# A change to a kernel

A Trainium2 kernel in raw Bass. Each change is traced through the code before it is run; then its result is given, and at the end why.

## The inputs

From the reference program:

~~~python
kernel_name = 'mk_cond_seq_d4_seqx_r4_55b397'
~~~

The reference program's inputs, by name, type and shape:

~~~text
x: float32 [2, 1024, 256]
cond_256: float32 [2, 64]
L0_cond_attn_gamma_w: float32 [256, 64]
L0_cond_attn_beta_w: float32 [256, 64]
L0_cond_W_q: float32 [256, 256]
L0_cond_W_k: float32 [256, 256]
L0_cond_W_v: float32 [256, 256]
L0_cond_W_o: float32 [256, 256]
L0_cond_attn_alpha_w: float32 [256, 64]
L0_cond_ffn_gamma_w: float32 [256, 64]
L0_cond_ffn_beta_w: float32 [256, 64]
L0_cond_gate_w: float32 [1024, 256]
L0_cond_hidden_w: float32 [1024, 256]
L0_cond_out_w: float32 [256, 1024]
L0_cond_out_b: float32 [256]
L0_cond_ffn_alpha_w: float32 [256, 64]
L1_cond_weight: float32 [256]
L1_cond_bias: float32 [256]
L1_cond_lin_w: float32 [256, 64]
L1_cond_lin_b: float32 [256]
L2_cond_norm_w: float32 [256, 64]
L2_cond_up_w: float32 [2048, 256]
L2_cond_down_w: float32 [256, 1024]
L3_cond_Wd: float32 [128, 256]
L3_cond_bd: float32 [128]
L3_cond_Wu: float32 [256, 128]
L3_cond_bu: float32 [256]
L3_cond_Wdd: float32 [32768, 64]
L3_cond_bdd: float32 [32768]
L3_cond_Wdu: float32 [32768, 64]
L3_cond_bdu: float32 [32768]
~~~

## The kernel

This version passes the check below. Parts that the changes do not touch are left out, as marked.

~~~python
from contextlib import ExitStack
import concourse.bass as bass
from concourse import mybir
F32 = mybir.dt.float32
F32R = mybir.dt.float32r
BF16 = mybir.dt.bfloat16
ALU = mybir.AluOpType
ACT = mybir.ActivationFunctionType
AX = mybir.AxisListType
B, S, D = 2, 1024, 256
T = B * S
P = 128
KD = D // P
CH = 512
NCH = T // CH
HEADS, HD = 16, 16
JH = 4
NQ = HEADS // JH
QUADS = B * NQ
NCOND = 64
HID = 1024
NJ = HID // P
BN = 128
KT = S // P
# ... lines 25 to 30 left out
UCOLS = (2 * KD * HID + NJ * D) // QUADS
HGROUPS = 16
GW = 4 * CH
MAGIC = 12582912.0
# ... lines 35 to 77 stand in the diff
    with ctx:
        origin = -(-nc.sbuf_base // 32) * 32
        cursor = [origin]
        def place(name, shape, dtype):
            size = 2 if dtype == BF16 else 4
            for n in shape[1:]:
                size *= n
            at = cursor[0]
            cursor[0] += -(-size // 32) * 32
            assert cursor[0] <= nc.sbuf_usable_end, (name, cursor[0])
            return nc.alloc_sbuf_tensor_at(name, list(shape), dtype, offset=at)
        def sem(name):
            return ctx.enter_context(nc.semaphore(name))
        x_t = place("x_t", [P, KD, T], F32)
# ... lines 92 to 94 left out
        vecs = place("vecs", [P, 6, KD], F32)
        cv = place("cv", [P, 8, KD, B], F32)
# ... lines 97 to 111 left out
        ffn_hi = place("ffn_hi", [P, QUADS * UCOLS], F32R)
        ffn_lo = place("ffn_lo", [P, QUADS * UCOLS], F32R)
# ... lines 114 to 138 left out
        q_st = place("q_st", [P, RING, JH * S], BF16)
        k_st = place("k_st", [P, RING, JH * S], BF16)
# ... lines 141 to 156 left out
        bdu_raw = place("bdu_raw", [P, D], F32)
        cursor[0] = phase_at
        o_c = place("o_c", [P, KD, CH], F32)
        l_c = place("l_c", [P, KD, CH], F32)
# ... lines 161 to 183 stand in the diff
        dnf = place("dnf", [P, CH], F32)
        dn_hi = place("dn_hi", [P, CH], F32R)
        dn_lo = place("dn_lo", [P, CH], F32R)
        osb = place("osb", [P, 2, CH], F32)
        ps = ctx.enter_context(nc.psum_tensor("ps", [P, 8, CH], F32))
        d_qk = nc.dram_tensor("d_qk", (2, 3, QUADS, JH * HD, S), BF16).ap()
        d_o = nc.dram_tensor("d_o", (QUADS, JH * HD, S), F32).ap()
        d_l = nc.dram_tensor("d_l", (QUADS, JH * HD, S), F32).ap()
        d_hyp = nc.dram_tensor("d_hyp", (2 * B, HGROUPS * GW), F32).ap()
        def cs(c):
            return slice(c * CH, (c + 1) * CH)
        def three(pe, dst, pairs, start=True, stop=True):
            n = len(pairs)
            for i, (w_hi, w_lo, x_hi, x_lo) in enumerate(pairs):
                nc.tensor.matmul(dst, w_hi, x_hi, start=start and i == 0, stop=False)
                nc.tensor.matmul(dst, w_lo, x_hi, start=False, stop=False)
                last = nc.tensor.matmul(dst, w_hi, x_lo, start=False, stop=stop and i == n - 1)
            return last
        x_loaded = [sem(f"x_loaded{c}") for c in range(NCH)]
# ... lines 203 to 217 left out
        with nc.Block() as block:
            @block.sync
            def _(sp):
                x_v = x_in.rearrange("(k p) t -> p k t", p=P)
                sp.dma_start(x_t[:, :, cs(0)], x_v[:, :, cs(0)]).then_inc(x_loaded[0], 16)
                sp.dma_start(condw[:], condw_in).then_inc(cond_loaded, 16)
                sp.dma_start(cond[:], cond_in).then_inc(cond_loaded, 16)
                sp.dma_start(vecs[:], vecs_in).then_inc(vecs_loaded, 16)
                sp.dma_start(w1_raw[:], w1_in).then_inc(w1_loaded, 16)
                for c in range(1, NCH):
                    sp.dma_start(x_t[:, :, cs(c)], x_v[:, :, cs(c)]).then_inc(x_loaded[c], 16)
# ... lines 229 to 231 left out
                for c in range(NCH):
                    for m in range(4):
                        sp.wait_ge(qk_lo, 4 * c + m + 1)
                        quad = (c // 2) * NQ + 2 * (m % 2)
                        dst = d_qk[m // 2, :, quad:quad + 2, :, (c % 2) * CH:(c % 2 + 1) * CH]
                        sp.dma_start(dst.rearrange("a i r t -> (i r) a t"),
                                     parts[:, c % 2, m, :, :]).then_inc(parts_stored[c % 2], 16)
                for par in range(2):
                    sp.wait_ge(parts_stored[par], 16 * 4 * NCH // 2)
# ... lines 241 to 267 left out
            def _(act):
                def square(c):
                    act.wait_ge(x_loaded[c], 16)
                    if c >= 2:
                        act.wait_ge(sqs1_done, c - 1)
                    nc.scalar.activation(sq1[:, c % 2], x_t[:, :, cs(c)],
                                         ACT.Square).then_inc(sq1_done, 1)
# ... lines 275 to 277 left out
                nc.scalar.copy(w1_hi[:], w1_raw[:]).then_inc(w_hi_done, 1)
                nc.scalar.copy(wo_hi[:], wo_raw[:]).then_inc(w_hi_done, 1)
                act.wait_ge(const_set, 3)
                act.wait_ge(cv_done, 1)
                for c in range(NCH):
# ... lines 283 to 288 left out
                    for k in range(KD):
                        b = c // 2
                        nc.scalar.activation(h_hi[:, k, cs(c)], xn1[:, c % 2, k, :], ACT.Identity,
                                             bias=cv[:, AB, k, b:b + 1],
                                             scale=cv[:, AG, k, b:b + 1]).then_inc(h_hi_done, 1)
                    if c + 2 < NCH:
                        square(c + 2)
                def mid(c, m):
                    act.wait_ge(rem_done, 4 * c + m + 1)
                    nc.scalar.copy(parts[:, c % 2, m, 1, :], rem[:, m, :]).then_inc(qk_mid, 1)
                for c in range(NCH):
                    if c >= 2:
                        act.wait_ge(parts_stored[c % 2], 64)
                    for m in range(4):
                        act.wait_ge(qk_ready, 4 * c + m + 1)
                        nc.scalar.copy(parts[:, c % 2, m, 0, :], ps[:, m, :]).then_inc(qk_hi, 1)
# ... lines 305 to 308 left out
                for k in range(KD):
                    nc.scalar.activation(tar[:, k, :], cv[:, LIN, k, :], ACT.Tanh,
                                         bias=vecs[:, V_LINB, k:k + 1]).then_inc(tar_done, 1)
            @block.vector
            def _(dve):
                def sum_squares(c):
                    dve.wait_ge(sq1_done, c + 1)
                    if c >= 2:
                        dve.wait_ge(stat1_ready, c - 1)
                    nc.vector.tensor_tensor(sqs1[:, c % 2], sq1[:, c % 2, 0], sq1[:, c % 2, 1],
                                            ALU.add).then_inc(sqs1_done, 1)
                sum_squares(0)
                dve.wait_ge(cond_ready, 1)
                nc.vector.tensor_copy(cv[:].rearrange("p m k b -> p (m k b)"),
                                      ps[:, 7, 0:8 * KD * B]).then_inc(cv_done, 1)
                dve.wait_ge(cv_done, 1)
                sum_squares(1)
                for c in range(NCH):
                    b = c // 2
                    dve.wait_ge(std1_done, c + 1)
                    nc.vector.reciprocal(rstd1[:, c % 2], std1[:, c % 2]).then_inc(rstd1_done, 1)
# ... lines 330 to 400 left out
            def _(pe):
                pe.wait_ge(cond_loaded, 32)
                for m in range(8):
                    for k in range(KD):
                        col = (m * KD + k) * B
                        last = nc.tensor.matmul(ps[:, 7, col:col + B],
# ... lines 407 to 415 left out
                for c in range(NCH):
# ... lines 417 to 427 left out
                    for t in range(CH // P):
# ... lines 429 to 431 left out
                        last = three(pe, ps[:, 4 + t // 2, (t % 2) * D:(t % 2 + 1) * D], [
# ... lines 433 to 461 left out
        ST_BANK, AV_BANK, HYP_BANK, MAX_BANK = 0, 4, 5, 6
# ... lines 463 to 468 left out
        with nc.Block() as block:
            @block.sync
            def _(sp):
# ... lines 472 to 507 left out
                def store_av(i, c):
                    sp.wait_ge(av_out, 2 * i + c + 2)
                    for j in range(JH):
                        for dram, row in ((d_o, 32 * j), (d_l, 32 * j + HD)):
                            if isinstance(i, int):
                                dst = dram[i, HD * j:HD * (j + 1), cs(c)]
                            else:
                                dst = dram[bass.ds(i, 1), HD * j:HD * (j + 1), cs(c)].rearrange(
# ... lines 516 to 636 left out
            def _(dve):
# ... lines 638 to 642 left out
                def close_maxima(quad, more):
# ... lines 644 to 655 left out
                    for step, (dst, a, b) in enumerate((
# ... lines 657 to 660 left out
                        if step:
                            dve.wait_ge(neg_split, quad * 4 + step)
                        if b is None:
                            nc.vector.tensor_copy(dst, a).then_inc(neg_split, 1)
                        else:
                            nc.vector.tensor_tensor(dst, a, b, ALU.subtract).then_inc(neg_split, 1)
# ... lines 667 to 680 left out
                step = 0
# ... lines 682 to 692 left out
                for gen, _, _, hi, _ in jobs:
                    nc.vector.tensor_copy(hi, gen).then_inc(gen_step, 1)
# ... lines 695 to 699 left out
            def _(pe):
# ... lines 701 to 714 left out
                def scores(i, slot, s, pair):
                    c, kt = s // KT, s % KT
                    pe.wait_ge(exp_done, (i * STEPS + s) * 2 + (pair + 1))
                    for j in (2 * pair, 2 * pair + 1):
                        last = nc.tensor.matmul(
# ... lines 720 to 723 left out
                    last.then_inc(st_ready, 1)
                def values(i, s, half):
# ... lines 726 to 738 left out
                    for j in range(JH):
                        last = nc.tensor.matmul(ps[32 * j:32 * j + 32, AV_BANK, cols],
                                                v_aug[:, kt, j, :], probs[:, s % 2, j, cols],
                                                start=kt == 0, stop=kt == KT - 1)
                    if half == 1 or whole:
                        last.then_inc(av_done, 1)
                def generate(i, gi):
# ... lines 746 to 749 left out
                    for j in range(4):
                        last = nc.tensor.matmul(ps[32 * j:32 * j + 32, HYP_BANK, :], hyp_c[:],
                                                hyp_w[:, gi, j * CH:(j + 1) * CH],
                                                start=True, stop=True)
                    last.then_inc(hyp_ready, 1)
                def quad_products(i, tiles_of):
                    cur = i % RING
                    tiles = []
# ... lines 758 to 761 left out
                    tiles = iter(tiles)
                    for s in range(STEPS):
# ... lines 764 to 767 left out
                        for part in range(4):
# ... lines 769 to 776 left out
                            for ahead, n in [next(tiles, (0, 0))]:
# ... lines 778 to 797 left out
                quad_products(QUADS - 2, 1)
                quad_products(QUADS - 1, 0)
        steps = schedule()
        ol_loaded, linv_done, onorm_done = sem("ol_loaded"), sem("linv_done"), sem("onorm_done")
# ... lines 802 to 813 stand in the diff
        z_ready, x4_done, l1_ready = sem("z_ready"), sem("x4_done"), sem("l1_ready")
        dnf_done, dn_hi_done, dn_lo_done = sem("dnf_done"), sem("dn_hi_done"), sem("dn_lo_done")
        l2_ready, osb_done = sem("l2_ready"), sem("osb_done")
        out_stored = [sem("out_stored0"), sem("out_stored1")]
        up_hi_done, up_lo_done = sem("up_hi_done"), sem("up_lo_done")
# ... lines 819 to 829 stand in the diff
            if st[0] == "G":
                return gf_done, NJ * st[1] + st[2] + 1
            return ht_done, 2 * tile_no(st[1], st[2]) + st[3] + 1
        pair_steps = list(pair_n)
        misc = []
# ... lines 835 to 847 stand in the diff
        misc_at = {(st, f): n for n, (st, f, _) in enumerate(misc)}
        def misc_bank(st, f=0):
# ... lines 850 to 856 stand in the diff
        with nc.Block() as block:
            @block.sync
# ... lines 859 to 865 stand in the diff
                            rows = dram[b * NQ + 2 * k:b * NQ + 2 * k + 2, :, cs(half)]
                            sp.dma_start(dst[:, k, :], rows.rearrange("i r t -> (i r) t")).then_inc(
                                ol_loaded, 16)
                load_chunk(0)
                for u in range(8):
                    if u >= 2:
                        sp.wait_ge(up_lo_done, u - 1)
                    k, q = u // 4, u % 4
                    sp.dma_start(up_raw[:, u % 2], up_in[:, k, q * CH:(q + 1) * CH]).then_inc(
                        up_loaded[u % 2], 16)
                    if u == 3:
# ... lines 877 to 885 stand in the diff
                            sp.dma_start(y_v[:, f, cs(c)], osb[:, f]).then_inc(
                                out_stored[f], 16)
                for f in range(KD):
                    sp.wait_ge(out_stored[f], 16 * NCH)
            @block.gpsimd
            def _(pool):
                for u in range(8):
                    k, q = u // 4, u % 4
                    pool.wait_ge(up_loaded[u % 2], 16 * (u // 2 + 1))
                    nc.gpsimd.tensor_copy(up_hi[:, k, q * CH:(q + 1) * CH],
                                          up_raw[:, u % 2]).then_inc(up_hi_done, 1)
                    pool.wait_ge(up_hi_done, u + 1)
                    nc.gpsimd.tensor_tensor(up_lo[:, k, q * CH:(q + 1) * CH], up_raw[:, u % 2],
                                            up_hi[:, k, q * CH:(q + 1) * CH].bitcast(F32),
                                            ALU.subtract).then_inc(up_lo_done, 1)
            @block.scalar
            def _(act):
                def square(st_next):
                    n = root_n[st_next]
                    if n:
                        act.wait_ge(*sq_read(n - 1))
                    nc.scalar.activation(sq[:], x_t[:, :, cs(st_next[1])],
                                         ACT.Square).then_inc(sq_done, 1)
                def free_act_sb(st):
                    u = pair_n[st]
                    if u >= 2:
                        act.wait_ge(*pair_free(pair_steps[u - 2]))
                    return act_sb[:, u % 2], ps[:, 2 * (u % 2) + (st[0] == "U"), :]
# ... lines 914 to 951 stand in the diff
                                    scale=cv[:, FG, k, b:b + 1]).then_inc(n_hi_done, 1)
                            else:
                                nc.scalar.activation(
                                    h3_hi[:, k], xn[:, k], ACT.Identity,
                                    scale=norm_s[:, k, b:b + 1]).then_inc(n_hi_done, 1)
                    elif kind == "G":
                        n = NJ * c + st[2]
# ... lines 959 to 974 stand in the diff
                        n = 2 * tile_no(c, st[2]) + st[3]
                        dst, src = free_act_sb(st)
                        act.wait_ge(u_ready, n + 1)
                        nc.scalar.activation(dst, src, ACT.Gelu).then_inc(gelu_done, 1)
                    elif kind == "T":
                        n = tile_no(c, st[2])
# ... lines 981 to 983 left out
                        nc.scalar.copy(qt[:].rearrange("p j t -> p (j t)"),
                                       ps[:, misc_bank(st), :].bitcast(BF16)).then_inc(qt_done, 1)
                    elif kind == "D":
                        n = tile_no(c, st[2])
                        act.wait_ge(d_ready, n + 1)
                        if n >= 2:
# ... lines 990 to 1001 stand in the diff
                def sum_squares(st_next):
                    dve.wait_ge(sq_done, root_n[st_next] + 1)
# ... lines 1004 to 1063 stand in the diff
                                                        ALU.add).then_inc(hf_done, 1)
                            else:
# ... lines 1066 to 1072 stand in the diff
                            nc.vector.tensor_tensor(lo[:, k], sq[:, k], hi[:, k].bitcast(F32),
                                                    ALU.subtract).then_inc(n_lo_done, 1)
                    elif kind == "G":
# ... lines 1076 to 1094 stand in the diff
                        nc.vector.tensor_tensor(sqs[:], xc[:, 0], xc[:, 1],
                                                ALU.add).then_inc(sqs_done, 1)
                    elif kind == "U":
                        t, jj = st[2], st[3]
                        n = 2 * tile_no(c, t) + jj
                        dve.wait_ge(gelu_done, n + 1)
                        u = pair_n[st] % 2
                        nc.vector.tensor_tensor(ht[:, t % 2, cs(jj)], act_sb[:, u],
                                                ps[:, 2 * u, :], ALU.mult).then_inc(ht_done, 1)
# ... lines 1104 to 1113 stand in the diff
                        nc.vector.tensor_scalar(a[:, 1:2], a[:, 0:1], 1e-5, None,
                                                ALU.max).then_inc(q_step, 1)
                        dve.wait_ge(q_step, 7 * n + 2)
                        nc.vector.reciprocal(a[:, 2:3], a[:, 1:2]).then_inc(q_step, 1)
                        nc.vector.tensor_scalar(a[:, 3:4], a[:, 1:2], wmean[:, 1:2], 1.0 / 127.0,
                                                ALU.mult, ALU.mult).then_inc(q_step, 1)
                        dve.wait_ge(q_step, 7 * n + 3)
                        nc.vector.tensor_scalar(a[:, 0:1], a[:, 2:3], 127.0, None,
                                                ALU.mult).then_inc(q_step, 1)
                        dve.wait_ge(q_step, 7 * n + 5)
                        nc.vector.tensor_scalar(h, h, a[:, 0:1], -128.0, ALU.mult,
# ... lines 1125 to 1133 left out
                    elif kind == "Z":
                        t = st[2]
                        n = tile_no(c, t)
                        dve.wait_ge(z_ready, n + 1)
                        tok = xc[:, :, t * P:(t + 1) * P]
# ... lines 1139 to 1159 stand in the diff
                def take_misc(st, f=0):
                    n = misc_at[st, f]
                    if n >= 2:
                        pe.wait_ge(*misc[n - 2][2])
                    return ps[:, misc_bank(st, f), :]
                def take_pair(st):
                    u = pair_n[st]
                    if u >= 2:
                        pe.wait_ge(*pair_free(pair_steps[u - 2]))
                    return ps[:, 2 * (u % 2), :], ps[:, 2 * (u % 2) + 1, :]
                for st in steps:
# ... lines 1171 to 1184 stand in the diff
                                         stop=True).then_inc(stat_ready, 1)
                    elif kind == "G":
# ... lines 1187 to 1194 stand in the diff
                                at = k * 2 * HID + which * HID + j * P
                                pairs.append((ffn_hi[:, at:at + P], ffn_lo[:, at:at + P],
                                              h2_hi[:, k], h2_lo[:, k]))
                            last = three(pe, banks[which], pairs)
                        last.then_inc(g_ready, 1)
                    elif kind == "O":
                        j = st[2]
                        n = NJ * c + j
                        pe.wait_ge(g_hi_done, n + 1)
                        pe.wait_ge(g_lo_done, n + 1)
                        if c and j == 0:
                            pe.wait_ge(y_out, 2 * c)
# ... lines 1207 to 1214 stand in the diff
                        if (t, jj) == (0, 0):
                            pe.wait_ge(n_hi_done, 2 * norm_n["R", c] + 2)
                            pe.wait_ge(n_lo_done, 2 * norm_n["R", c] + 2)
                            if c == 0:
                                pe.wait_ge(up_lo_done, 8)
                        banks = take_pair(st)
                        ts = slice(t * P, (t + 1) * P)
                        for which in range(2):
                            us = slice(which * HID + jj * CH, which * HID + (jj + 1) * CH)
                            last = three(pe, banks[which], [
                                (h3_hi[:, k, ts], h3_lo[:, k, ts], up_hi[:, k, us],
                                 up_lo[:, k, us]) for k in range(KD)])
                        last.then_inc(u_ready, 1)
                    elif kind == "T":
                        n = tile_no(c, st[2])
                        dst = take_misc(st).bitcast(BF16)
                        pe.wait_ge(qb_done, n + 1)
                        for j in range(NJ):
                            last = nc.tensor.transpose(dst[:, j * P:(j + 1) * P],
                                                       qb[:, n % 2, j * P:(j + 1) * P], ident16[:])
                        last.then_inc(t_ready, 1)
                    elif kind == "D":
                        n = tile_no(c, st[2])
                        dst = take_misc(st)
                        pe.wait_ge(qt_done, n + 1)
                        for j in range(NJ):
                            last = nc.tensor.matmul(dst[:, 0:D], qt[:, j], tern[:, j],
                                                    start=j == 0, stop=j == NJ - 1)
                        last.then_inc(d_ready, 1)
                    elif kind == "Z":
                        n = tile_no(c, st[2])
                        dst = take_misc(st)
                        pe.wait_ge(y_done, n + 1)
                        for k in range(KD):
                            last = nc.tensor.transpose(dst[:, k * P:(k + 1) * P],
# ... lines 1250 to 1262 stand in the diff
                            three(pe, take_misc(st, f), [
                                (wu_hi[:, b, fs], wu_lo[:, b, fs], dn_hi[:], dn_lo[:])
                            ]).then_inc(l2_ready, 1)
def laid_out(x, cond_256, L0_cond_attn_gamma_w, L0_cond_attn_beta_w, L0_cond_W_q, L0_cond_W_k,
# ... lines 1267 to 1280 left out
    vecs = np.stack([L0_cond_out_b, L1_cond_weight, L1_cond_bias, L1_cond_lin_b, L3_cond_bu, bd])
    tiles = L0_cond_out_w.T.reshape(NJ, P, D).transpose(1, 0, 2).reshape(P, NJ * D)
    gate_hidden = halves(np.concatenate([L0_cond_gate_w.T, L0_cond_hidden_w.T], axis=1))
    wdd = L3_cond_Wdd.reshape(BN, 2, P, NCOND).transpose(1, 3, 2, 0)
    wdu = L3_cond_Wdu.reshape(D, 2, BN // 2, NCOND).transpose(1, 3, 2, 0)
    return {
        "x": x.reshape(T, D).T,
        "cond": cond_256.T,
# ... lines 1289 to 1303 left out
def kernel(**inputs):
# ... lines 1305 to 1309 left out
    for name, a in laid_out(**{k: np.asarray(v) for k, v in inputs.items()}).items():
        a = np.ascontiguousarray(a)
        arrays[f"in_{name}"] = a
        args.append(nc.dram_tensor(f"in_{name}", a.shape, mybir.dt.from_np(a.dtype),
# ... lines 1314 to 1318 left out
~~~

## The check

Each version is built for the chip and then run in the instruction-level simulator with its race detector on. The run must end, and the outputs must be finite and agree with the reference within bounds. A version can fail by a data race, a semaphore race, a deadlock, NaN or inf, wrong values, a read of memory that it has not written, or a refusal by the build. The simulator fills memory that was never written with NaN and refuses most reads of bytes that still belong to an earlier tile.

## Change 1, to the kernel above

~~~diff
--- before.py
+++ after.py
@@ -35,43 +35,64 @@
 AG, AB, AA, FG, FB, FA, NRM, LIN = range(8)
 V_OUTB, V_W, V_B, V_LINB, V_BU, V_BD = range(6)
 Q_PARTS, K_PARTS = (0, 1, 2, 0, 1, 0), (0, 0, 0, 1, 1, 2)
+def pieces(c, groups):
+    return [[(kind, c) for kind in group.split()] for group in groups.split(",")]
+def normalise(c):
+    return pieces(c, "N1,N2,N3,W W1,W2,W3,S S1,S2,S3,S4")
+def layer_norm(c):
+    return pieces(c, "M2,M3,V V1,V2,V3,V4,R R1,R2,R3,R4")
+def adapter(c):
+    return pieces(c, "X1,X2,L L1 L2,Y Y1")
+def gated_slots(c):
+    slots = []
+    for j in range(NJ + 2):
+        slots.append([st for st, there in ((("G", c, j), j < NJ),
+                                           (("H", c, j - 1), 1 <= j <= NJ),
+                                           (("O", c, j - 2), j >= 2)) if there])
+    slots[-1] += [("E", c), ("E1", c), ("M", c), ("M1", c)]
+    return slots
+def up_slots(c):
+    slots = []
+    tiles = CH // P
+    for t in range(tiles + 2):
+        slots.append(([("U", c, t, 0)] if t < tiles else [])
+                     + ([("Z", c, t - 3)] if t >= 3 else [])
+                     + ([("T", c, t - 2)] if t >= 2 else []))
+        slots.append(([("U", c, t, 1), ("Q", c, t)] if t < tiles else [])
+                     + ([("D", c, t - 2)] if t >= 2 else []))
+    slots.append([("Z", c, tiles - 1)])
+    return slots
+def weave(slots, chain):
+    out, n = [], 0
+    for i, slot in enumerate(slots):
+        out += slot
+        while n < len(chain) * (i + 1) // len(slots):
+            out += chain[n]
+            n += 1
+    return out
 def schedule():
-    out = [("N", 0), ("W", 0), ("S1", 0)]
+    tiles = CH // P
+    out = sum(normalise(0), [])
+    trail = []
     for c in range(NCH):
-        extra = {j: [] for j in range(NJ)}
-        if c >= 1:
-            extra[0] += [("M", c - 1)]
-            extra[1] += [("V", c - 1)]
-            extra[3] += [("R", c - 1)]
-        if c >= 2:
-            extra[0] += [("X", c - 2)]
-            extra[2] += [("L1", c - 2)]
-            extra[4] += [("L2", c - 2)]
-        if c + 1 < NCH:
-            extra[3] += [("N", c + 1)]
-            extra[5] += [("W", c + 1)]
-            extra[6] += [("S1", c + 1)]
-        for j in range(NJ):
-            out.append(("G", c, j))
-            if j >= 1:
-                out.append(("O", c, j - 1))
-            out += extra[j]
-        out += [("O", c, NJ - 1), ("E", c)]
-        if c >= 1:
-            late = {0: [("M", c)], 1: [("V", c)], 2: [("R", c)]} if c == NCH - 1 else {}
-            out += up_block(c - 1, late)
-    out += up_block(NCH - 1, {0: [("X", NCH - 2)], 1: [("L1", NCH - 2)], 2: [("L2", NCH - 2)]})
-    out += [("X", NCH - 1), ("L1", NCH - 1), ("L2", NCH - 1)]
-    return out
-def up_block(c, extra):
-    out = []
-    for t in range(CH // P + 1):
-        if t < CH // P:
-            out += [("U", c, t, 0), ("U", c, t, 1), ("Q", c, t)]
-        if t >= 1:
-            out += [("T", c, t - 1), ("D", c, t - 1), ("Z", c, t - 1)]
-        out += extra.get(t, [])
-    return out
+        slots = gated_slots(c)
+        for i, step in enumerate(trail):
+            slots[i] += step
+        if c == 0:
+            out += weave(slots, normalise(1))
+            continue
+        out += weave(slots, layer_norm(c - 1))
+        up = up_slots(c - 1)
+        trail = up[2 * tiles:]
+        chain = adapter(c - 2) if c >= 2 else []
+        chain += normalise(c + 1) if c + 1 < NCH else layer_norm(c)
+        out += weave(up[:2 * tiles], chain)
+    up = up_slots(NCH - 1)
+    for i, step in enumerate(trail):
+        up[i] += step
+    out += weave(up[:len(trail)], [])
+    out += weave(up[len(trail):], adapter(NCH - 2))
+    return out + sum(adapter(NCH - 1), [])
 def build(nc, x_in, cond_in, condw_in, vecs_in, w1_in, wo_in, ffn_in, up_in, down_in,
           hyp_in, wd_in, bdd_in, wu_in, bdu_in, ident_in, out):
     ctx = ExitStack()
@@ -161,23 +182,23 @@
         o4_hi = place("o4_hi", [P, KD, CH], F32R)
         o4_lo = place("o4_lo", [P, KD, CH], F32R)
         up_raw = place("up_raw", [P, 2, CH], F32)
+        y_sb = up_raw
         up_hi = place("up_hi", [P, KD, 2 * HID], F32R)
         up_lo = place("up_lo", [P, KD, 2 * HID], F32R)
         sq = place("sq", [P, KD, CH], F32)
         sqs = place("sqs", [P, CH], F32)
         std = place("std", [P, CH], F32)
-        rstd = place("rstd", [P, CH], F32)
         xn = place("xn", [P, KD, CH], F32)
         h2_hi = place("h2_hi", [P, KD, CH], F32R)
         h2_lo = place("h2_lo", [P, KD, CH], F32R)
         act_sb = place("act_sb", [P, 2, CH], F32)
         gf = place("gf", [P, 2, CH], F32)
-        g_hi = place("g_hi", [P, 2, CH], F32R)
-        g_lo = place("g_lo", [P, 2, CH], F32R)
+        g_hi = place("g_hi", [P, 3, CH], F32R)
+        g_lo = place("g_lo", [P, 3, CH], F32R)
         h3_hi = place("h3_hi", [P, KD, CH], F32R)
         h3_lo = place("h3_lo", [P, KD, CH], F32R)
         ht = place("ht", [P, 2, HID], F32)
-        amax = place("amax", [P, 2, 4], F32)
+        amax = place("amax", [P, 4, 4], F32)
         qb = place("qb", [P, 2, HID], BF16)
         qt = place("qt", [P, NJ, P], BF16)
         ytok = place("ytok", [P, 2, D], F32)
@@ -802,12 +823,12 @@
         o4_hi_done, o4_lo_done = sem("o4_hi_done"), sem("o4_lo_done")
         w_ready, x1_done = sem("w_ready"), sem("x1_done")
         sq_done, sqs_done, stat_ready = sem("sq_done"), sem("sqs_done"), sem("stat_ready")
-        std_done, rstd_done, xn_done = sem("std_done"), sem("rstd_done"), sem("xn_done")
+        std_done, rstd_done, scaled_done = sem("std_done"), sem("rstd_done"), sem("scaled_done")
         hf_done, n_hi_done, n_lo_done = sem("hf_done"), sem("n_hi_done"), sem("n_lo_done")
         g_ready, silu_done, gf_done = sem("g_ready"), sem("silu_done"), sem("gf_done")
         g_hi_done, g_lo_done, out_ready = sem("g_hi_done"), sem("g_lo_done"), sem("out_ready")
         y_out, x2_done, xc_done = sem("y_out"), sem("x2_done"), sem("xc_done")
-        xr_done, x3_done = sem("xr_done"), sem("x3_done")
+        x3_done = sem("x3_done")
         u_ready, gelu_done, ht_done = sem("u_ready"), sem("gelu_done"), sem("ht_done")
         q_step, qb_done, t_ready = sem("q_step"), sem("qb_done"), sem("t_ready")
         qt_done, d_ready, y_done = sem("qt_done"), sem("d_ready"), sem("y_done")
@@ -819,11 +840,11 @@
         up_loaded = [sem("up_loaded0"), sem("up_loaded1")]
         def nth(kinds):
             return {st: n for n, st in enumerate(s for s in steps if s[0] in kinds)}
-        stat_n = nth(("S1", "M", "V", "R"))
-        root_n = nth(("S1", "V", "R"))
-        norm_n = nth(("S1", "R"))
+        stat_n = nth(("S", "M", "V", "R"))
+        root_n = nth(("S", "V", "R"))
+        norm_n = nth(("S", "R"))
         pair_n = nth(("G", "U"))
-        o4_n = nth(("N", "X"))
+        o4_n = nth(("N2", "X1"))
         def tile_no(c, t):
             return (CH // P) * c + t
         def pair_free(st):
@@ -835,13 +856,13 @@
         for st in steps:
             kind, c = st[0], st[1]
             tn = tile_no(c, st[2]) if kind in ("T", "D", "Z") else 0
-            for f in range(KD if kind in ("W", "L2") else 1):
+            for f in range(KD if kind in ("W", "Y") else 1):
                 root = root_n.get(st, 0) + 1
                 free = {
                     "W": (x1_done, 2 * c + f + 1), "M": (xc_done, c + 1),
-                    "S1": (std_done, root), "V": (std_done, root), "R": (std_done, root),
+                    "S": (std_done, root), "V": (std_done, root), "R": (std_done, root),
                     "T": (qt_done, tn + 1), "D": (y_done, tn + 1), "Z": (x4_done, tn + 1),
-                    "L1": (dn_lo_done, c + 1), "L2": (osb_done, 2 * c + f + 1),
+                    "L": (dnf_done, c + 1), "Y": (osb_done, 2 * c + f + 1),
                 }.get(kind)
                 if free:
                     misc.append((st, f, free))
@@ -850,7 +871,7 @@
             return 6 + misc_at[st, f] % 2
         def o4_read(n):
             kind, c = list(o4_n)[n]
-            return (w_ready, 2 * c + 2) if kind == "N" else (l1_ready, c + 1)
+            return (w_ready, 2 * c + 2) if kind == "N2" else (l1_ready, c + 1)
         def sq_read(n):
             st = list(root_n)[n]
             return (n_lo_done, 2 * norm_n[st] + 2) if st in norm_n else (sqs_done, stat_n[st] + 1)
@@ -859,7 +880,7 @@
             def _(sp):
                 def load_chunk(c):
                     if c:
-                        sp.wait_ge(o4_lo_done, o4_n["N", c - 1] + 1)
+                        sp.wait_ge(o4_lo_done, o4_n["N2", c - 1] + 1)
                     b, half = c // 2, c % 2
                     for k in range(KD):
                         for dst, dram in ((o_c, d_o), (l_c, d_l)):
@@ -877,9 +898,9 @@
                         load_chunk(1)
                 y_v = out.rearrange("(k p) t -> p k t", p=P)
                 for st in steps:
-                    if st[0] == "N" and st[1] >= 2:
-                        load_chunk(st[1])
-                    if st[0] == "L2":
+                    if st[0] == "N3" and 1 <= st[1] < NCH - 1:
+                        load_chunk(st[1] + 1)
+                    if st[0] == "Y1":
                         c = st[1]
                         for f in range(KD):
                             sp.wait_ge(osb_done, 2 * c + f + 1)
@@ -914,38 +935,40 @@
                 for st in steps:
                     kind, c = st[0], st[1]
                     b = c // 2
-                    if kind in ("N", "X"):
+                    if kind in ("N2", "X1"):
                         n = o4_n[st]
                         if n:
                             act.wait_ge(*o4_read(n - 1))
-                        if kind == "N":
+                        if kind == "N2":
                             act.wait_ge(onorm_done, c + 1)
                             nc.scalar.copy(o4_hi[:], o_c[:]).then_inc(o4_hi_done, 1)
                         else:
                             act.wait_ge(x4_done, 4 * c + 4)
                             nc.scalar.copy(o4_hi[:], x_t[:, :, cs(c)]).then_inc(o4_hi_done, 1)
-                    elif kind == "W":
+                    elif kind == "W2":
                         act.wait_ge(x1_done, 2 * c + 2)
-                        square(("S1", c))
-                    elif kind == "M":
+                        square(("S", c))
+                    elif kind == "M2":
                         act.wait_ge(xc_done, c + 1)
                         square(("V", c))
-                    elif kind in ("S1", "V", "R"):
-                        act.wait_ge(stat_ready, stat_n[st] + 1)
-                        if root_n[st]:
-                            act.wait_ge(rstd_done, root_n[st])
-                        e = 1 if kind == "V" else 0
-                        nc.scalar.activation(std[:], ps[:, misc_bank(st), :], ACT.Sqrt,
+                    elif kind == "V3":
+                        act.wait_ge(x3_done, 2 * c + 2)
+                        square(("R", c))
+                    elif kind in ("S1", "V1", "R1"):
+                        stat = (kind[0], c)
+                        act.wait_ge(stat_ready, stat_n[stat] + 1)
+                        if root_n[stat]:
+                            act.wait_ge(scaled_done, root_n[stat])
+                        e = 1 if kind == "V1" else 0
+                        nc.scalar.activation(std[:], ps[:, misc_bank(stat), :], ACT.Sqrt,
                                              bias=eps[:, e:e + 1]).then_inc(std_done, 1)
-                        if kind == "V":
-                            act.wait_ge(x3_done, 2 * c + 2)
-                            square(("R", c))
-                            continue
-                        act.wait_ge(xn_done, norm_n[st] + 1)
+                    elif kind in ("S3", "R3"):
+                        act.wait_ge(scaled_done, root_n[kind[0], c] + 1)
                         if c:
-                            act.wait_ge(g_ready if kind == "S1" else u_ready, NJ * c)
+                            act.wait_ge(*((g_ready, NJ * c) if kind == "S3" else
+                                          (u_ready, 2 * tile_no(c, 0))))
                         for k in range(KD):
-                            if kind == "S1":
+                            if kind == "S3":
                                 nc.scalar.activation(
                                     h2_hi[:, k], xn[:, k], ACT.Identity,
                                     bias=cv[:, FB, k, b:b + 1],
@@ -959,16 +982,20 @@
                         dst, src = free_act_sb(st)
                         act.wait_ge(g_ready, n + 1)
                         nc.scalar.activation(dst, src, ACT.Silu).then_inc(silu_done, 1)
+                    elif kind == "H":
+                        n = NJ * c + st[2]
                         act.wait_ge(gf_done, n + 1)
-                        if n >= 2:
-                            act.wait_ge(out_ready, n - 1)
-                        nc.scalar.copy(g_hi[:, n % 2], gf[:, n % 2]).then_inc(g_hi_done, 1)
+                        if n >= 3:
+                            act.wait_ge(out_ready, n - 2)
+                        nc.scalar.copy(g_hi[:, n % 3], gf[:, n % 2]).then_inc(g_hi_done, 1)
                     elif kind == "E":
                         act.wait_ge(out_ready, NJ * c + NJ)
-                        last = max(n for s, n in norm_n.items() if steps.index(s) < steps.index(st))
-                        act.wait_ge(hf_done, 2 * last + 2)
+                        if c:
+                            act.wait_ge(x2_done, 2 * c)
+                        else:
+                            act.wait_ge(up_lo_done, 8)
                         for f in range(KD):
-                            nc.scalar.activation(xn[:, f], ps[:, 4 + f, :], ACT.Identity,
+                            nc.scalar.activation(y_sb[:, f], ps[:, 4 + f, :], ACT.Identity,
                                                  bias=fa_bias[:, f, b:b + 1],
                                                  scale=cv[:, FA, f, b:b + 1]).then_inc(y_out, 1)
                     elif kind == "U":
@@ -990,12 +1017,12 @@
                             act.wait_ge(z_ready, n - 1)
                         nc.scalar.activation(ytok[:, n % 2], ps[:, misc_bank(st), 0:D],
                                              ACT.Identity,
-                                             scale=amax[:, n % 2, 3:4]).then_inc(y_done, 1)
+                                             scale=amax[:, n % 4, 3:4]).then_inc(y_done, 1)
                     elif kind == "L1":
                         act.wait_ge(l1_ready, c + 1)
                         if c:
                             act.wait_ge(l2_ready, 2 * c)
-                        nc.scalar.activation(dn_hi[:], ps[:, misc_bank(st), :], ACT.Relu,
+                        nc.scalar.activation(dn_hi[:], ps[:, misc_bank(("L", c)), :], ACT.Relu,
                                              bias=vecs[:, V_BD, 0:1]).then_inc(dn_hi_done, 1)
             @block.vector
             def _(dve):
@@ -1004,60 +1031,65 @@
                     dve.wait_ge(stat_ready, stat_n[st_next]) if stat_n[st_next] else None
                     nc.vector.tensor_tensor(sqs[:], sq[:, 0], sq[:, 1],
                                             ALU.add).then_inc(sqs_done, 1)
-                def times_rstd(st, dst, done, value):
-                    n = root_n[st]
+                def scaled(stat, dst):
+                    n = root_n[stat]
                     dve.wait_ge(std_done, n + 1)
-                    nc.vector.reciprocal(rstd[:], std[:]).then_inc(rstd_done, 1)
+                    nc.vector.reciprocal(std[:], std[:]).then_inc(rstd_done, 1)
                     dve.wait_ge(rstd_done, n + 1)
-                    nc.vector.tensor_tensor(dst, x_t[:, :, cs(st[1])],
-                                            rstd[:].unsqueeze(1).broadcast_to([P, KD, CH]),
-                                            ALU.mult).then_inc(done, 1)
-                    dve.wait_ge(done, value)
+                    nc.vector.tensor_tensor(dst, x_t[:, :, cs(stat[1])],
+                                            std[:].unsqueeze(1).broadcast_to([P, KD, CH]),
+                                            ALU.mult).then_inc(scaled_done, 1)
+                    dve.wait_ge(scaled_done, n + 1)
                 for st in steps:
                     kind, c = st[0], st[1]
                     b = c // 2
                     xc = x_t[:, :, cs(c)]
-                    if kind == "N":
+                    if kind == "N1":
                         dve.wait_ge(ol_loaded, 64 * c + 64)
                         nc.vector.reciprocal(l_c[:], l_c[:]).then_inc(linv_done, 1)
                         dve.wait_ge(linv_done, c + 1)
                         nc.vector.tensor_tensor(o_c[:], o_c[:], l_c[:],
                                                 ALU.mult).then_inc(onorm_done, 1)
+                    elif kind == "N3":
                         dve.wait_ge(onorm_done, c + 1)
-                        dve.wait_ge(o4_hi_done, o4_n[st] + 1)
+                        dve.wait_ge(o4_hi_done, o4_n["N2", c] + 1)
                         nc.vector.tensor_tensor(o4_lo[:], o_c[:], o4_hi[:].bitcast(F32),
                                                 ALU.subtract).then_inc(o4_lo_done, 1)
-                    elif kind == "X":
-                        dve.wait_ge(o4_hi_done, o4_n[st] + 1)
+                    elif kind == "X2":
+                        dve.wait_ge(o4_hi_done, o4_n["X1", c] + 1)
                         nc.vector.tensor_tensor(o4_lo[:], xc, o4_hi[:].bitcast(F32),
                                                 ALU.subtract).then_inc(o4_lo_done, 1)
-                    elif kind == "W":
+                    elif kind == "W1":
                         for f in range(KD):
                             dve.wait_ge(w_ready, 2 * c + f + 1)
                             nc.vector.scalar_tensor_tensor(
-                                xc[:, f], ps[:, misc_bank(st, f), :], cv[:, AA, f, b:b + 1],
+                                xc[:, f], ps[:, misc_bank(("W", c), f), :], cv[:, AA, f, b:b + 1],
                                 xc[:, f], ALU.mult, ALU.add).then_inc(x1_done, 1)
-                        sum_squares(("S1", c))
-                    elif kind == "M":
-                        dve.wait_ge(stat_ready, stat_n[st] + 1)
+                    elif kind == "W3":
+                        sum_squares(("S", c))
+                    elif kind == "M3":
+                        sum_squares(("V", c))
+                    elif kind == "V4":
+                        sum_squares(("R", c))
+                    elif kind == "M1":
+                        dve.wait_ge(stat_ready, stat_n["M", c] + 1)
                         nc.vector.tensor_tensor(
-                            xc, xc, ps[:, misc_bank(st), :].unsqueeze(1).broadcast_to([P, KD, CH]),
+                            xc, xc,
+                            ps[:, misc_bank(("M", c)), :].unsqueeze(1).broadcast_to([P, KD, CH]),
                             ALU.subtract).then_inc(xc_done, 1)
-                        sum_squares(("V", c))
-                    elif kind == "V":
-                        times_rstd(st, xc, xr_done, c + 1)
+                    elif kind == "V2":
+                        scaled(("V", c), xc)
                         for k in range(KD):
                             nc.vector.tensor_scalar(xc[:, k], xc[:, k], ln_scale[:, k:k + 1],
                                                     ln_bias[:, k, b:b + 1], ALU.mult,
                                                     ALU.add).then_inc(x3_done, 1)
-                        sum_squares(("R", c))
-                    elif kind in ("S1", "R"):
-                        n = norm_n[st]
+                    elif kind in ("S2", "R2"):
+                        n = norm_n[kind[0], c]
                         if n:
                             dve.wait_ge(n_hi_done, 2 * n)
-                        times_rstd(st, xn[:], xn_done, n + 1)
+                        scaled((kind[0], c), xn[:])
                         for k in range(KD):
-                            if kind == "S1":
+                            if kind == "S2":
                                 nc.vector.tensor_scalar(sq[:, k], xn[:, k],
                                                         cv[:, FG, k, b:b + 1],
                                                         cv[:, FB, k, b:b + 1], ALU.mult,
@@ -1066,7 +1098,9 @@
                                 nc.vector.tensor_scalar(sq[:, k], xn[:, k],
                                                         norm_s[:, k, b:b + 1], None,
                                                         ALU.mult).then_inc(hf_done, 1)
-                        hi, lo = (h2_hi, h2_lo) if kind == "S1" else (h3_hi, h3_lo)
+                    elif kind in ("S4", "R4"):
+                        n = norm_n[kind[0], c]
+                        hi, lo = (h2_hi, h2_lo) if kind == "S4" else (h3_hi, h3_lo)
                         for k in range(KD):
                             dve.wait_ge(hf_done, 2 * n + k + 1)
                             dve.wait_ge(n_hi_done, 2 * n + k + 1)
@@ -1076,19 +1110,21 @@
                         n = NJ * c + st[2]
                         dve.wait_ge(silu_done, n + 1)
                         if n >= 2:
-                            dve.wait_ge(g_hi_done, n - 1)
+                            dve.wait_ge(g_lo_done, n - 1)
                         u = pair_n[st] % 2
                         nc.vector.tensor_tensor(gf[:, n % 2], act_sb[:, u], ps[:, 2 * u + 1, :],
                                                 ALU.mult).then_inc(gf_done, 1)
+                    elif kind == "H":
+                        n = NJ * c + st[2]
                         dve.wait_ge(gf_done, n + 1)
                         dve.wait_ge(g_hi_done, n + 1)
-                        nc.vector.tensor_tensor(g_lo[:, n % 2], gf[:, n % 2],
-                                                g_hi[:, n % 2].bitcast(F32),
+                        nc.vector.tensor_tensor(g_lo[:, n % 3], gf[:, n % 2],
+                                                g_hi[:, n % 3].bitcast(F32),
                                                 ALU.subtract).then_inc(g_lo_done, 1)
-                    elif kind == "E":
+                    elif kind == "E1":
                         for f in range(KD):
                             dve.wait_ge(y_out, 2 * c + f + 1)
-                            nc.vector.tensor_tensor(xc[:, f], xc[:, f], xn[:, f],
+                            nc.vector.tensor_tensor(xc[:, f], xc[:, f], y_sb[:, f],
                                                     ALU.add).then_inc(x2_done, 1)
                         dve.wait_ge(x2_done, 2 * c + 2)
                         dve.wait_ge(stat_ready, stat_n["M", c])
@@ -1104,10 +1140,10 @@
                     elif kind == "Q":
                         t = st[2]
                         n = tile_no(c, t)
-                        h, a = ht[:, t % 2, :], amax[:, t % 2]
+                        h, a = ht[:, t % 2, :], amax[:, n % 4]
                         dve.wait_ge(ht_done, 2 * n + 2)
-                        if n >= 2:
-                            dve.wait_ge(y_done, n - 1)
+                        if n >= 4:
+                            dve.wait_ge(y_done, n - 3)
                         nc.vector.tensor_reduce(a[:, 0:1], h, axis=AX.X, op=ALU.max,
                                                 apply_absolute_value=True).then_inc(q_step, 1)
                         dve.wait_ge(q_step, 7 * n + 1)
@@ -1139,21 +1175,21 @@
                         nc.vector.tensor_tensor(
                             tok, ps[:, misc_bank(st), 0:D].rearrange("p (k t) -> p k t", k=KD),
                             tok, ALU.add).then_inc(x4_done, 1)
-                    elif kind == "L1":
+                    elif kind == "L2":
                         dve.wait_ge(dn_hi_done, c + 1)
-                        nc.vector.tensor_scalar(dnf[:], ps[:, misc_bank(st), :],
+                        nc.vector.tensor_scalar(dnf[:], ps[:, misc_bank(("L", c)), :],
                                                 vecs[:, V_BD, 0:1], 0.0, ALU.add,
                                                 ALU.max).then_inc(dnf_done, 1)
                         dve.wait_ge(dnf_done, c + 1)
                         nc.vector.tensor_tensor(dn_lo[:], dnf[:], dn_hi[:].bitcast(F32),
                                                 ALU.subtract).then_inc(dn_lo_done, 1)
-                    elif kind == "L2":
+                    elif kind == "Y1":
                         for f in range(KD):
                             dve.wait_ge(l2_ready, 2 * c + f + 1)
                             if c:
                                 dve.wait_ge(out_stored[f], 16 * c)
                             nc.vector.scalar_tensor_tensor(
-                                osb[:, f], ps[:, misc_bank(st, f), :], vecs[:, V_BU, f:f + 1],
+                                osb[:, f], ps[:, misc_bank(("Y", c), f), :], vecs[:, V_BU, f:f + 1],
                                 xc[:, f], ALU.add, ALU.add).then_inc(osb_done, 1)
             @block.tensor
             def _(pe):
@@ -1171,14 +1207,14 @@
                     kind, c = st[0], st[1]
                     b = c // 2
                     if kind == "W":
-                        pe.wait_ge(o4_hi_done, o4_n["N", c] + 1)
-                        pe.wait_ge(o4_lo_done, o4_n["N", c] + 1)
+                        pe.wait_ge(o4_hi_done, o4_n["N2", c] + 1)
+                        pe.wait_ge(o4_lo_done, o4_n["N2", c] + 1)
                         for f in range(KD):
                             fs = slice(f * P, (f + 1) * P)
                             three(pe, take_misc(st, f), [
                                 (wo_hi[:, k, fs], wo_lo[:, k, fs], o4_hi[:, k], o4_lo[:, k])
                                 for k in range(KD)]).then_inc(w_ready, 1)
-                    elif kind in ("S1", "M", "V", "R"):
+                    elif kind in ("S", "M", "V", "R"):
                         dst = take_misc(st)
                         pe.wait_ge(sqs_done, stat_n[st] + 1)
                         nc.tensor.matmul(dst, mean_w[:], sqs[:], start=True,
@@ -1187,8 +1223,8 @@
                         j = st[2]
                         banks = take_pair(st)
                         if j == 0:
-                            pe.wait_ge(n_hi_done, 2 * norm_n["S1", c] + 2)
-                            pe.wait_ge(n_lo_done, 2 * norm_n["S1", c] + 2)
+                            pe.wait_ge(n_hi_done, 2 * norm_n["S", c] + 2)
+                            pe.wait_ge(n_lo_done, 2 * norm_n["S", c] + 2)
                         for which in range(2):
                             pairs = []
                             for k in range(KD):
@@ -1207,8 +1243,8 @@
                         for f in range(KD):
                             at = KD * 2 * HID + j * D + f * P
                             last = three(pe, ps[:, 4 + f, :], [
-                                (ffn_hi[:, at:at + P], ffn_lo[:, at:at + P], g_hi[:, n % 2],
-                                 g_lo[:, n % 2])], start=j == 0, stop=j == NJ - 1)
+                                (ffn_hi[:, at:at + P], ffn_lo[:, at:at + P], g_hi[:, n % 3],
+                                 g_lo[:, n % 3])], start=j == 0, stop=j == NJ - 1)
                         last.then_inc(out_ready, 1)
                     elif kind == "U":
                         t, jj = st[2], st[3]
@@ -1250,13 +1286,13 @@
                                                        ytok[:, n % 2, k * P:(k + 1) * P],
                                                        ident32[:])
                         last.then_inc(z_ready, 1)
-                    elif kind == "L1":
+                    elif kind == "L":
                         dst = take_misc(st)
-                        pe.wait_ge(o4_hi_done, o4_n["X", c] + 1)
-                        pe.wait_ge(o4_lo_done, o4_n["X", c] + 1)
+                        pe.wait_ge(o4_hi_done, o4_n["X1", c] + 1)
+                        pe.wait_ge(o4_lo_done, o4_n["X1", c] + 1)
                         three(pe, dst, [(wd_hi[:, b, k], wd_lo[:, b, k], o4_hi[:, k], o4_lo[:, k])
                                         for k in range(KD)]).then_inc(l1_ready, 1)
-                    elif kind == "L2":
+                    elif kind == "Y":
                         pe.wait_ge(dn_lo_done, c + 1)
                         for f in range(KD):
                             fs = slice(f * P, (f + 1) * P)
~~~

### Trace

1. Inventory, in diff order.
   - `schedule` is rebuilt from `pieces`, `gated_slots`, `up_slots` and `weave`; most old steps are split per engine (N1..N3, W..W3, S..S4, M..M3, V..V4, R..R4, X1/X2, L..L2, Y/Y1, H, E1).
   - SBUF: `y_sb` aliases `up_raw`, `rstd` goes, `g_hi`/`g_lo` get 3 slots, `amax` gets 4.
   - Semaphores: `scaled_done` replaces `xn_done`, and `xr_done` goes.
   - The counters `stat_n`, `root_n`, `norm_n`, `o4_n` and the misc banks 6/7 are re-keyed; the free signal of L becomes `dnf_done`.
   - SP: `load_chunk` hangs on N3 and the stores on Y1.
   - ACT, DVE and PE branches are renamed; waits change in G, H, E and Q, among others.

2. Schedule by hand. `normalise` gives 10 pieces, `layer_norm` 10, `adapter` 4 ("X1,X2,L L1 L2,Y Y1"). `gated_slots` gives 10 slots, the last ending E, E1, M, M1. `up_slots` gives 6*2+1 = 13; the trail is slots 8..12, five lists.
   - Sequence: norm(0); gated 0 with norm 1; gated 1 with LN 0; up 0 with norm 2; gated 2 + trail 0 with LN 1; up 1 with adapter 0 and norm 3; gated 3 + trail 1 with LN 2; up 2 with adapter 1 and LN 3; up 3 + trail 2, then adapters 2 and 3.
   - Every engine loops over this one list. If every wait names an earlier step, or an earlier engine within the same step, no cycle can form.

3. Does a wait point forward?
   - S3(1) waits `g_ready` 8. It follows slot 8 of gated 0, and G(0,7) is in slot 7.
   - R3(3) waits `u_ready` 2*12 = 24. In up 2 the 14 pieces over 8 slots give 14*7//8 = 12 after slot 6, so R3 (index 12) comes after slot 7, which holds U(2,3,1).
   - X1(2) waits `x4_done` 12. Z(2,3) is trail entry 4, in slot 4 of up 3; adapter 2 starts in up[5:].
   - For X1(0), Z(0,3) is in gated 2 slot 4, and adapter 0 comes in up 1.
   None points forward.

4. Do counters match list order? Stats run S0, S1, M0, V0, R0, S2, M1, and so on. On DVE, W3(1) after slot 5 precedes E1(0) in slot 9, so `sqs_done` rises in `stat_n` order. In gated c, V4(c-1) follows slot 5 and R slot 6, before E1(c). E1 waits `stat_ready, stat_n["M", c]`, so `sqs` is free. Squares W2, M2, V3 follow `root_n`: S0, S1, V0, R0, S2.

5. `std` is inverted in place. ACT writes it after `act.wait_ge(scaled_done, root_n[stat])`, when all earlier products have read it. DVE waits `std_done`, then `rstd_done`, then multiplies. The Trainium skill's Vector engine page warns that an unsynchronised same-engine read after write can be stale; `dve.wait_ge(rstd_done, n + 1)` and `dve.wait_ge(scaled_done, n + 1)` close both.

6. `xn` and `sq`. S2/R2 write them after `dve.wait_ge(n_hi_done, 2 * n)`, so ACT has finished the last read of `xn`. `sq`'s old squares were summed before `sqs_done`, `stat_ready` and `std_done`. The next square, M2(0), has S1 as previous root and waits `n_lo_done` 2*1+2 = 4, set by S4(1) at the end of gated 0. V3 waits `sqs_done` of V.

7. Are `h2`/`h3` overwritten under PE? S3 waits `NJ * c`, R3 waits `2 * tile_no(c, 0)` = 8c. The lo halves wait `n_hi_done`, so they inherit that order.

8. Gate ring. G at n writes `gf[n % 2]` after `g_lo_done` n-1, so H(n-2) is finished on both ACT (its hi copy precedes the lo) and DVE. H(n-2) is in slot n-1. H at n=3 writes `g_hi[0]` after `out_ready` 1, which is O(0) in slot 2; H(3) is in slot 4. For n=31 the wait is 29, O(28). `g_lo` follows `g_hi_done`. PE reads `n % 3`, the same slot. This ring is sound.

9. `y_sb` over `up_raw`: can E(0) write while the loads still use it? E(0) waits `up_lo_done` 8. Pool waits each `up_loaded` at its full 16s, then `up_hi_done`, then reads for lo, so load, both reads and the write are chained. SP reaches u=7 after `load_chunk(1)`, which needs only N3(0). Later E waits `x2_done` 2c, DVE's last read. Dropping the old `hf_done` wait is harmless, since `xn` is no longer E's target.

10. `amax` and Q. Slot n%4; Q waits `y_done` n-3, so D(n-4), the reader of `a[:, 3:4]`, is done. Is `qb[n % 2]` still guarded, since the old wait n-1 implied T(n-2)? The lines that write `qb` are left out, so a wait on `t_ready` there cannot be read. In list order T(n-2) sits in slot 2t and Q in 2t+1; for n=12, T(10) is in slot 0 of up 3. List order alone does not order PE against DVE, so this stays open on unseen lines and cannot carry a fault.

11. Misc banks. `take_misc` waits for the consumer of the entry two back.
   - L is read by ACT (L1), then by DVE after `dn_hi_done`; its free signal `dnf_done` follows both reads.
   - S/V/R free on `std_done`, M on `xc_done`, W on `x1_done`.
   - Each consumer stands in the same piece as its producer, so a wait two back looks backward. In Y, f=1 waits on entry n-1, an earlier step.
   - Banks 4/5: E reads after `out_ready` 8c+8; O(c,0) waits `y_out` 2c.

12. `o4` and loads. Order N2(0), N2(1), N2(2), X1(0), N2(3), X1(1..3). `o4_read` waits PE's use of both halves, and the lo follows `o4_hi_done`. `load_chunk(c+1)` at N3(c), c=1,2, waits `o4_lo_done`, after every read of `o_c` and `l_c`; chunk 1 is loaded early. `ol_loaded` reaches 64(c+1) with no other chunk in flight.

13. Vectors on `x_t`: E1 waits `y_out`, and W3 waited for ACT's square. V2 scales in place after `scaled_done`; V3 waits `x3_done` 2c+2. X1 reads after `x4_done`, and X2 is ordered through `o4_hi_done`.

14. Space: -2048 for `rstd`, +4096 for the g rings, +32 for `amax`, net +2080 bytes per partition. The total cannot be formed from the printed lines. Operands keep their engines and dtypes.

15. Weighing: no printed line yields a cycle, race or wrong count. The riskiest new access is E(0) writing over `up_raw`, closed by `act.wait_ge(up_lo_done, 8)`. The residual doubt is the unseen guard on `qb` and the space total. The forecast is a pass.

Verdict before the run: it passes the check (chance of passing: 85 in 100).

### Result

The version passed the check.

## Why change 1 passed

A near version deadlocked:

~~~text
DeadlockException: Deadlock detected!
simulate(): machine quiescent with 9 timeline(s) still parked — deadlock:
  Core 0: PE waits for DVE, DVE waits for PE.
  The program has branches, so an instruction said to be still to come may never run.
  Core 0: PE is stuck at I-7263 (EventSemaphore, just before kernel.py:1285): dnf_done (Sem206) is 2 and must be >= 3. DVE I-5620 (TensorScalarPtr, kernel.py:1180) would add 1, but comes 1 instruction after I-5618, where DVE is stuck; 1 more instruction would add to it.
[cut]
~~~

From that version to this one:

~~~diff
--- before.py
+++ after.py
@@ -36,12 +36,12 @@
 V_OUTB, V_W, V_B, V_LINB, V_BU, V_BD = range(6)
 Q_PARTS, K_PARTS = (0, 1, 2, 0, 1, 0), (0, 0, 0, 1, 1, 2)
+def pieces(c, groups):
+    return [[(kind, c) for kind in group.split()] for group in groups.split(",")]
 def normalise(c):
-    return [(kind, c) for kind in ("N1", "N2", "N3", "W", "W1", "W2", "W3",
-                                   "S", "S1", "S2", "S3", "S4")]
+    return pieces(c, "N1,N2,N3,W W1,W2,W3,S S1,S2,S3,S4")
 def layer_norm(c):
-    return [(kind, c) for kind in ("M2", "M3", "V", "V1", "V2", "V3", "V4",
-                                   "R", "R1", "R2", "R3", "R4")]
+    return pieces(c, "M2,M3,V V1,V2,V3,V4,R R1,R2,R3,R4")
 def adapter(c):
-    return [(kind, c) for kind in ("X1", "X2", "L", "L1", "L2", "Y", "Y1")]
+    return pieces(c, "X1,X2,L L1 L2,Y Y1")
 def gated_slots(c):
     slots = []
@@ -63,15 +63,15 @@
     slots.append([("Z", c, tiles - 1)])
     return slots
-def weave(slots, pieces):
+def weave(slots, chain):
     out, n = [], 0
     for i, slot in enumerate(slots):
         out += slot
-        while n < len(pieces) * (i + 1) // len(slots):
-            out.append(pieces[n])
+        while n < len(chain) * (i + 1) // len(slots):
+            out += chain[n]
             n += 1
     return out
 def schedule():
     tiles = CH // P
-    out = normalise(0)
+    out = sum(normalise(0), [])
     trail = []
     for c in range(NCH):
@@ -85,7 +85,7 @@
         up = up_slots(c - 1)
         trail = up[2 * tiles:]
-        pieces = adapter(c - 2) if c >= 2 else []
-        pieces += normalise(c + 1) if c + 1 < NCH else layer_norm(c)
-        out += weave(up[:2 * tiles], pieces)
+        chain = adapter(c - 2) if c >= 2 else []
+        chain += normalise(c + 1) if c + 1 < NCH else layer_norm(c)
+        out += weave(up[:2 * tiles], chain)
     up = up_slots(NCH - 1)
     for i, step in enumerate(trail):
@@ -93,5 +93,5 @@
     out += weave(up[:len(trail)], [])
     out += weave(up[len(trail):], adapter(NCH - 2))
-    return out + adapter(NCH - 1)
+    return out + sum(adapter(NCH - 1), [])
 def build(nc, x_in, cond_in, condw_in, vecs_in, w1_in, wo_in, ffn_in, up_in, down_in,
           hyp_in, wd_in, bdd_in, wu_in, bdu_in, ident_in, out):
~~~

The easiest break is the woven order against the two misc banks. `take_misc` makes PE wait on the free signal of the entry two back, here `(dnf_done, c + 1)` for L. PE and DVE both walk the same list, so L2, which raises `dnf_done`, must precede any DVE step that needs a misc entry two or more after L. `pieces(c, "X1,X2,L L1 L2,Y Y1")` keeps it there.

In the near version seven single steps were spread over the eight slots of `up[len(trail):]` in up 3: 7*(i+1)//8 puts L(2) after slot 8, L1 after 9, L2 after 10. The misc entries then run Z(3,1), T(3,2), L(2), D(3,2), Z(3,2). Z(3,2), in slot 10, needs L(2)'s bank, so PE waits for `dnf_done` 3. DVE meets Z(3,2) just before L2(2) and sits at `dve.wait_ge(z_ready, n + 1)`, as the message's "DVE waits for PE" says. The message matches: `dnf_done` is 2, must be 3, and the `tensor_scalar` into `dnf` lies behind DVE's stall; its line 1285, where PE is stuck, is the transpose of the Z branch.

Now four pieces over eight slots put L L1 L2 together after slot 10. Z(3,3), two entries after L, follows L2. The rule comes from the code; the message confirms it.

On a chip. No chip run of this version is shown, and a pass in the simulator leaves that open.

The trace in hindsight. The forecast was right. Step 11 decided it: "Each consumer stands in the same piece as its producer" is the protection that the near version lacked, though the trace did not name it in its closing or work out Z after L. Step 4 is false in "S0, S1, M0, V0, R0, S2, M1": M1 stands in the last slot of gated 1 and S2 is woven into up 0, so M1 precedes S2. Its `root_n` order is right. Step 2 is false in "Every engine loops over this one list": Pool runs only `for u in range(8)`, as step 9 uses it. Step 10 rested on the left-out `qb` lines and step 14 on an unformed space total; the pass settles the space total for the build, and for `qb` only that the simulator found no race.

To carry over. When a static schedule is woven for engines that walk one list, check for each rotating PSUM bank that the step freeing an entry precedes, in the list, the entry that reuses its bank and any consumer of that entry on the freeing engine.
